# A change to a kernel

A Trainium2 kernel in raw Bass. Each change is traced through the code before it is run; then its result is given, and at the end why.

## The inputs

From the reference program:

~~~python
kernel_name = 'mk_decoder_preln_d1_seqx_r4_586e8d'
~~~

The reference program's inputs, by name, type and shape:

~~~text
x: float32 [4, 512, 256]
ctx_1024: float32 [4, 512, 256]
mask_BxS2_bk1: bool [4, 512]
L0_attn_W_Q: float32 [16, 64, 256]
L0_attn_W_K: float32 [16, 64, 256]
L0_attn_W_V: float32 [16, 64, 256]
L0_attn_W_O: float32 [16, 256, 64]
L0_xattn_Wq: float32 [256, 256]
L0_xattn_bq: float32 [256]
L0_xattn_Wk: float32 [256, 256]
L0_xattn_bk: float32 [256]
L0_xattn_Wv: float32 [256, 256]
L0_xattn_bv: float32 [256]
L0_xattn_Wo: float32 [256, 256]
L0_xattn_bo: float32 [256]
L0_ffn_wqkv: float32 [2, 256, 1536]
L0_ffn_q_scale: float32 [2, 64]
L0_ffn_k_scale: float32 [2, 64]
L0_ffn_wo: float32 [2, 512, 256]
L0_ffn_ln_g: float32 [2, 256]
L0_ffn_ln_b: float32 [2, 256]
L0_ffn_w1: float32 [2, 256, 1364]
L0_ffn_b1: float32 [2, 1364]
L0_ffn_w2: float32 [2, 682, 256]
L0_ffn_b2: float32 [2, 256]
~~~

## The kernel

This version passes the check below. Parts that the changes do not touch are left out, as marked.

~~~python
from contextlib import ExitStack
import numpy as np
import concourse.bass as bass
from concourse import mybir
F32 = mybir.dt.float32
F32R = mybir.dt.float32r
U8 = mybir.dt.uint8
ALU = mybir.AluOpType
ACT = mybir.ActivationFunctionType
AX = mybir.AxisListType
P = 128
B, S, D = 4, 512, 256
T = S // P
E2 = D // P
AH, ADH = 16, 64
# ... lines 16 to 19 left out
DEPTH, FH, FDH = 2, 8, 64
INNER = FH * FDH
FPAIRS = FH // 2
HID = int(D * 4 * 2 / 3)
NF = 6
FT = -(-HID // NF)
FL = HID - FT * (NF - 1)
W = 128
QK_SCALE = 8.0
NEG = -1e30
LN_EPS = 1e-5
NORM_EPS = 1e-12
TRI = [P * (i + 1) for i in range(T)]
S_TILES = ((3,), (2,), (1, 0))
TRI_AT = [sum(TRI[:i]) for i in range(T + 1)]
KEYB = [S - P * j for j in range(T)]
KEYB_AT = [0, 512, 1024, 896]
T_TILES = ((0,), (1, 3), (2,))
LOC = 2 * P
LOC_N = P + LOC * (T - 1)
GELU_T = 2
def loc_at(w):
    return 0 if w == 0 else P + LOC * (w - 1)
def constants():
    ident = np.eye(P, dtype=np.float32)
    i = np.arange(P)[:, None]
    j = np.arange(P)[None, :]
    causal = np.zeros((P, S), np.float32)
    causal[:, S - P:] = np.where(j <= i, 0.0, NEG)
    local = np.concatenate([np.where(i <= j, 0.0, NEG), np.where(j <= i, 0.0, NEG)], 1).astype(np.float32)
    heads = (i // XDH == j // XDH).astype(np.float32)
    half = np.arange(0, FDH, 2, dtype=np.float32)
    inv_freq = (1.0 / np.float32(10000.0) ** (half / np.float32(FDH))).astype(np.float32)
    t = np.arange(S, dtype=np.float32)
    freqs = t[:, None] * inv_freq[None, :]
    freqs = np.concatenate([freqs, freqs], -1)
    base = ((half + np.float32(0.4 * FDH)) / np.float32(1.4 * FDH)).astype(np.float32)
    power = ((t - S // 2) / np.float32(W // 2)).astype(np.float32)
    scale = (base[None, :] ** power[:, None]).astype(np.float32)
    scale = np.concatenate([scale, scale], -1)
    cos, sin = np.cos(freqs), np.sin(freqs)
    sign = np.where(np.arange(FDH) < FDH // 2, -1.0, 1.0).astype(np.float32)
    rot = np.stack([cos * scale, sin * sign * scale, cos / scale, sin * sign / scale])
    rot = rot.reshape(4, T, P, FDH).transpose(2, 0, 1, 3).astype(np.float32)
    return {"c_ident": ident, "c_causal": causal, "c_local": local, "c_heads": heads,
            "c_rot": np.ascontiguousarray(rot)}
def build(nc, a, out, x2_dram):
    with ExitStack() as ctx:
        def sem(name):
            return ctx.enter_context(nc.semaphore(name))
        def sbt(stack, name, shape, dt=F32):
            return stack.enter_context(nc.sbuf_tensor(name, shape, dt))
        psum = [ctx.enter_context(nc.psum_tensor(f"psum{i}", [P, 512], F32)) for i in range(8)]
        full = [sem(f"full{i}") for i in range(8)]
# ... lines 74 to 79 stand in the diff
        aw_lo = sbt(raw, "aw_lo", [P, 3, E2, 2 * P], F32R)
        raw.close()
        raw = ExitStack()
        wqkv_raw = sbt(raw, "wqkv_raw", [P, E2, 3 * INNER])
        raw.close()
        wqkv_lo = sbt(ctx, "wqkv_lo", [P, E2, 3 * INNER], F32R)
        stats = sbt(ctx, "stats", [P, 2, T, 12])
        mv = sbt(ctx, "mv", [P, 2, T, 2])
        rstd = sbt(ctx, "rstd", [P, 2, T])
        ab = ExitStack()
        raw = ExitStack()
        xnT_lo = sbt(raw, "xnT_lo", [P, B, E2, S], F32R)
        raw.close()
        x = sbt(ab, "x", [P, B, T, D])
        raw = ExitStack()
        xnT_hi = sbt(raw, "xnT_hi", [P, B, E2, S], F32R)
        raw.close()
        xnT = sbt(ab, "xnT", [P, E2, B, S])
        xwq = sbt(ab, "xwq", [P, E2, D])
        xwo = sbt(ab, "xwo", [P, E2, D])
        xbo = sbt(ab, "xbo", [P, D])
        xbq = sbt(ab, "xbq", [P, E2])
        xmask = sbt(ab, "xmask", [P, B, T], U8)
        xkeep = sbt(ab, "xkeep", [P, B, T])
        heads = sbt(ab, "heads", [P, P])
        kvm = sbt(ab, "kvm", [P, B, E2, P])
        r2 = ExitStack()
        kvs = sbt(r2, "kvs", [P, 2, E2, P])
        qm = sbt(r2, "qm", [P, E2, S])
        qr = sbt(r2, "qr", [P, E2, S])
        qT = sbt(r2, "qT", [P, 2, E2, S])
        qss = sbt(r2, "qss", [P, 2, E2])
        oxT = sbt(r2, "oxT", [P, 2, E2, S])
        r2.close()
        r2 = ExitStack()
        xn1 = sbt(r2, "xn1", [P, 2, T, D])
        r2.close()
        zT = sbt(ab, "zT", [P, B, PAIRS, S])
        woT = sbt(ab, "woT", [P, PAIRS, D])
        causal = sbt(ab, "causal", [P, S])
        xwkv = sbt(ab, "xwkv", [P, E2, 2 * D])
        xbkv = sbt(ab, "xbkv", [P, 2 * D])
        r1 = ExitStack()
        rowmax = sbt(r1, "rowmax", [P, 2, 2, T])
        negmax = sbt(r1, "negmax", [P, 2, 2, T])
        den = sbt(r1, "den", [P, 2, 2, T])
        rden = sbt(r1, "rden", [P, 2, 2, T])
# ... lines 127 to 133 stand in the diff
        probs = sbt(r1, "probs", [P, 2, 2, TRI_AT[T]])
        r1.close()
        r1 = ExitStack()
        ctxT = sbt(r1, "ctxT", [P, 2, E2, S])
        kv = sbt(r1, "kv", [P, 2, T, 2 * D])
        xn = sbt(r1, "xn", [P, 2, T, D])
        kf = sbt(r1, "kf", [P, 2, T, D])
        ktmp = sbt(r1, "ktmp", [P, T, D])
        knorm = sbt(r1, "knorm", [P, 2, T, XH])
        r1.close()
        ab.close()
        raw = ExitStack()
        w1_raw = sbt(raw, "w1_raw", [P, E2, 2 * HID])
        raw.close()
        w1_lo = sbt(ctx, "w1_lo", [P, E2, 2 * HID], F32R)
        w1_hi = sbt(ctx, "w1_hi", [P, E2, 2 * HID], F32R)
        w2 = sbt(ctx, "w2", [FT, NF, D])
        wo = sbt(ctx, "wo", [P, FPAIRS, D])
        lng = sbt(ctx, "lng", [P, DEPTH, E2])
        lnb = sbt(ctx, "lnb", [P, DEPTH, E2])
        b1 = sbt(ctx, "b1", [FT, DEPTH, 2, NF])
        b2 = sbt(ctx, "b2", [P, D])
        hs = sbt(ctx, "hs", [P, T, P])
        hn = sbt(ctx, "hn", [P, T, D])
        hnT_hi = sbt(ctx, "hnT_hi", [P, E2, S], F32R)
        hnT_lo = sbt(ctx, "hnT_lo", [P, E2, S], F32R)
        raw = ExitStack()
        hnT = sbt(raw, "hnT", [P, E2, S])
        raw.close()
        gl = sbt(ctx, "gl", [P, GELU_T, S])
        raw = ExitStack()
        wqkv_next = sbt(raw, "wqkv_next", [P, E2, 3 * INNER])
        raw.close()
        hid = sbt(ctx, "hid", [FT, NF, S])
        loT = sbt(ctx, "loT", [P, FPAIRS, S])
        local = sbt(ctx, "local", [P, LOC])
        lp = sbt(ctx, "lp", [P, 2, 2, LOC_N])
        lpT = sbt(ctx, "lpT", [P, 2, LOC_N])
        lmax = sbt(ctx, "lmax", [P, 2, 2, T])
        lneg = sbt(ctx, "lneg", [P, 2, 2, T])
        lden = sbt(ctx, "lden", [P, 2, 2, T])
        lrden = sbt(ctx, "lrden", [P, 2, 2, T])
        raw = ExitStack()
        x2 = sbt(raw, "x2", [P, B, T, D])
        raw.close()
        wqkv_hi = sbt(ctx, "wqkv_hi", [P, E2, 3 * INNER], F32R)
        sq = sbt(ctx, "sq", [P, 2, INNER])
        tab = [sbt(ctx, f"tab{l}", [P, 4, T, FDH]) for l in range(DEPTH)]
        rot = tab[DEPTH - 1]
        qk_scale = sbt(ctx, "qk_scale", [P, DEPTH, 2, FDH])
        hT_hi = sbt(ctx, "hT_hi", [P, E2, S + 1], F32R)
        hT_lo = sbt(ctx, "hT_lo", [P, E2, S + 1], F32R)
        ra = sbt(ctx, "ra", [P, 2, 2, INNER])
        rb = sbt(ctx, "rb", [P, 2, INNER])
        ss = sbt(ctx, "ss", [P, 2, FH])
        rn = sbt(ctx, "rn", [P, 2, T, 2, FH])
        lqz = sbt(ctx, "lqz", [P, FPAIRS, T, 2, P])
        lkT = sbt(ctx, "lkT", [P, FPAIRS, T, P])
        lv = sbt(ctx, "lv", [P, 2, T, INNER])
        ld_causal = sem("ld_causal")
        ld_local, ld_const, ld_xw, ld_wo = sem("ld_local"), sem("ld_const"), sem("ld_xw"), sem("ld_wo")
        ld_ctx = [sem(f"ld_ctx{b}") for b in range(B)]
        ld_x = [sem(f"ld_x{b}") for b in range(B)]
        ld_aw = sem("ld_aw")
        x_hi, a_hi, a_lo = sem("x_hi"), sem("a_hi"), sem("a_lo")
        set0 = sem("set0")
        ln_stats, ln_mv = sem("ln_stats"), sem("ln_mv")
# ... lines 201 to 206 stand in the diff
            sem(n) for n in ("k_keep", "k_min", "k_fin", "k_ss", "k_rec", "k_done"))
        k_exp, k_sq, k_sqrt = sem("k_exp"), sem("k_sq"), sem("k_sqrt")
        q_relu, q_exp, q_sq = sem("q_relu"), sem("q_exp"), sem("q_sq")
        q_fin, q_max, kvs_done = sem("q_fin"), sem("q_max"), sem("kvs_done")
        q_rn, bo_done = sem("q_rn"), sem("bo_done")
        x2_st = sem("x2_st")
        ld_rot, ld_small, ld_wqkv, ld_lwo, ld_w1, ld_w2 = (
            sem(n) for n in ("ld_rot", "ld_small", "ld_wqkv", "ld_lwo", "ld_w1", "ld_w2"))
        x2_b2 = sem("x2_b2")
        set1 = sem("set1")
        set2 = sem("set2")
        w_hi, w_lo = sem("w_hi"), sem("w_lo")
        w1_hi_ok, w1_lo_ok = sem("w1_hi_ok"), sem("w1_lo_ok")
        hn_hi, hn_lo = sem("hn_hi"), sem("hn_lo")
        h_hi = sem("h_hi")
        l_tab, l_ss, l_ssm, l_neg, l_rden = (
            sem(n) for n in ("l_tab", "l_ss", "l_ssm", "l_neg", "l_rden"))
        l_sq, l_exp = sem("l_sq"), sem("l_exp")
        l_q, l_rn, l_kadd, l_k, l_prob = (sem(n) for n in ("l_q", "l_rn", "l_kadd", "l_k", "l_prob"))
        hs_ld = sem("hs_ld")
        f_stats, f_mv, f_hn = (sem(n) for n in ("f_stats", "f_mv", "f_hn"))
        f_eps, f_rstd, f_b2 = (sem(n) for n in ("f_eps", "f_rstd", "f_b2"))
        x2_ld = [sem(f"x2_ld{b}") for b in range(B)]
        fin_done, out_st = sem("fin_done"), sem("out_st")
        passed_v, passed_p = sem("passed_v"), sem("passed_p")
        NU = PAIRS * B
        K_DMAS = 16 * 2 * 2
        def use_s(u, h, k):
            return k, 2 * u + h
        def use_x(b, e):
            return (3, b) if e == 0 else (4 + b % 2, b // 2)
        def use_t(u, h, k):
            n = 3 * h + k
            return 3 + n % 3, (3 if n % 3 == 2 else 2) * u + n // 3 + (B // 2 if n % 3 else B)
        def use_z(u):
            return 5, 3 * u + 2 + B // 2
        def use_q(u):
            return 6, u
        def use_v(u):
            return 7, 2 * u + 1
        def use_k(u):
            return 7, 2 * u
        count = [2 * NU] * 3 + [B + 2 * NU, B // 2 + 2 * NU, B // 2 + 3 * NU, NU, 2 * NU]
        plan = {}
        def take(key, bank):
            plan[key] = (bank, count[bank])
            count[bank] += 1
        STEPS = DEPTH * B
        SET1 = 3
        UNITS = STEPS * FPAIRS
        WO_PART = ("wo_0", "wo_1", "stats")
        SLOTS = ("wo_0 v q soft_now k wo_1 S T0 T1 stats norm exp AV Tqk apply bias",
                 "v soft_now S hnT q k T0 hid_0 hid_1 T1 hid_2 exp Tqk AV",
                 "soft_now v q hid_3 k T0 hid_4 T1 hid_5 AV S exp",
# ... lines 261 to 388 left out
        def _(sp):
# ... lines 390 to 418 left out
            def other_half(u):
                sp.wait_ge(k_hi, u + 1)
                for h in range(2):
                    for half in range(2):
                        sp.dma_start(k2[half * ADH:(half + 1) * ADH, h].bitcast(F32),
                                     k_round[h * ADH:(h + 1) * ADH].bitcast(F32)).then_inc(k_both, 16)
# ... lines 425 to 446 left out
                wait_read(sp, plan["xw", b, 0])
                wait_read(sp, plan["xw", b, 1])
                sp.dma_start(x2_dram[b].rearrange("(t p) e -> p t e", p=P), x[:, b, :, :]).then_inc(x2_st, 16)
            sp.wait_ge(ln_done, 3 * B)
            sp.wait_ge(x2_st, 16 * B)
            layer_wo(0)
            layer_w1(0)
            layer_w2(0)
            for l in range(DEPTH):
                sp.dma_start(lng[:, l, :], a["ln_g"][l]).then_inc(ld_small, 16)
                sp.dma_start(lnb[:, l, :], a["ln_b"][l]).then_inc(ld_small, 16)
                sp.dma_start(b1[:, l, :, :], a["b1"][l]).then_inc(ld_small, 16)
            sp.dma_start(b2[:, :], a["b2"][0].partition_broadcast(P)).then_inc(ld_small, 16)
            sp.wait_ge(set2, 1)
            for m in range(STEPS):
                l, b = divmod(m, B)
                for tp in range(2):
                    wait_read(sp, plan["wo", m, tp])
                if m:
                    sp.wait_ge(f_hn, m)
                sp.dma_start(hs[1:P, :, :], y[0:P - 1, b, :, P:D]).then_inc(hs_ld, 16)
                sp.dma_start(hs[0:1, 1:T, :], y[P - 1:P, b, 0:T - 1, P:D]).then_inc(hs_ld, 16)
                if b == B - 3 and l + 1 < DEPTH:
                    for tp in range(2):
                        wait_full(sp, plan["w2", m, tp])
                    src = a["wqkv"][l + 1].rearrange("(k p) c -> p k c", p=P)
                    sp.dma_start(wqkv_next[:, :, :], src).then_inc(ld_wqkv, 16)
                if b == B - 1 and l + 1 < DEPTH:
                    layer_wo(l + 1)
                    wait_full(sp, plan["w1a", m, NF - 1])
                    layer_w1(l + 1)
                    for tp in range(2):
                        wait_full(sp, plan["w2", m, tp])
                    layer_w2(l + 1)
                    sp.wait_ge(f_b2, B * (l + 1))
                    sp.dma_start(b2[:, :], a["b2"][l + 1].partition_broadcast(P)).then_inc(ld_small, 16)
                if m == STEPS - 3:
                    wait_full(sp, plan["k", STEPS - 1, T - 1])
                    sp.wait_ge(l_ssm, 2 * T * STEPS)
                    for i in range(B):
                        sp.dma_start(x2[:, i, :, :], x2_dram[i].rearrange("(t p) e -> p t e", p=P))\
                            .then_inc(x2_ld[i], 16)
            for b in range(B):
                dst = out[b].rearrange("(t p) e -> p t e", p=P)
                if b < B - 2:
                    sp.wait_ge(fin_done, b + 1)
                    sp.dma_start(dst, y[:, b, :, :]).then_inc(out_st, 16)
                else:
                    for tp in range(2):
                        wait_read(sp, plan["w2", STEPS - B + b, tp])
                        rows = slice(2 * tp, 2 * tp + 2)
                        sp.dma_start(dst[:, rows], y[:, b, rows, :]).then_inc(out_st, 16)
            sp.wait_ge(out_st, 16 * (B + 2))
# ... lines 500 to 505 stand in the diff
                pool.tensor_scalar(rstd[:, n % 2, :], mv[:, n % 2, :, 1], LN_EPS, None, ALU.add).then_inc(ln_eps, 1)
                pool.wait_ge(ln_eps, n + 1)
                pool.tensor_tensor(rstd[:, n % 2, :], rstd[:, n % 2, :], neg_half[:, 0:T], ALU.pow)\
                    .then_inc(ln_rstd, 1)
            for b in range(B):
                norm_rstd(b)
            def probabilities(u, j):
                for h in range(2):
                    pool.wait_ge(s_rden, 2 * u + (h + 1))
                    for i in range(T):
                        pr = probs[:, j % 2, h, TRI_AT[i]:TRI_AT[i + 1]]
                        ins = pool.tensor_tensor(pr, pr, rden[:, j % 2, h, i:i + 1].broadcast_to([P, TRI[i]]),
                                                 ALU.mult)
                    ins.then_inc(s_prob, 1)
            with pool.Fori(0, QUADS) as c:
                for j in range(QUNITS):
                    probabilities(c * QUNITS + j, j)
            def add_output_bias(b):
                if b == 0:
                    pool.wait_ge(ld_xw, 16 * 8)
                pool.wait_ge(ln_done, norm_no["norm2", b] + 1)
                for t in range(T):
                    ins = pool.tensor_tensor(x[:, b, t, :], x[:, b, t, :], xbo[:, :], ALU.add)
                ins.then_inc(bo_done, 1)
            def query_norms(s):
                pool.wait_ge(q_max, s + 1)
                pool.tensor_tensor(qss[:, s % 2, :], qss[:, s % 2, :], neg_half[:, 0:E2], ALU.pow).then_inc(q_rn, 1)
            def set_zeros():
                wait_early(pool)
                pool.memset(lqz[:, :, :, :, :], 0.0).then_inc(set1, 1)
                pool.memset(hT_hi[:, 1, 0:1].bitcast(F32), 0.0).then_inc(set1, 1)
                pool.memset(hT_lo[:, 1, 0:1].bitcast(F32), 0.0).then_inc(set1, 1)
            def set_first_shifted():
                pool.wait_ge(ln_done, 3 * B)
                pool.wait_ge(x2_st, 16 * B)
                pool.memset(hs[0:1, 0, :], 0.0).then_inc(set2, 1)
            def local_probabilities(u):
                for h in range(2):
                    pool.wait_ge(l_rden, 2 * u + h + 1)
                    pr = lp[:, u % 2, h, 0:P]
                    pool.tensor_tensor(pr, pr, lrden[:, u % 2, h, 0:1].broadcast_to([P, P]), ALU.mult)
                    pr = lp[:, u % 2, h, P:LOC_N].rearrange("p (w c) -> p w c", c=LOC)
                    r = lrden[:, u % 2, h, 1:T].rearrange("p (w o) -> p w o", o=1).broadcast_to([P, T - 1, LOC])
                    pool.tensor_tensor(pr, pr, r, ALU.mult).then_inc(l_prob, 1)
            def rotate_q(m, t):
                wait_read(pool, plan["q", m, t])
                q3 = ra[:, t % 2, 0, :]
                pool.tensor_tensor(q3, q3, rb[:, 0, :], ALU.add).then_inc(l_q, 1)
            def inverse_norms(m, t, i):
                pool.wait_ge(l_ssm, 2 * (T * m + t) + i + 1)
                pool.tensor_tensor(rn[:, m % 2, t, i, :], ss[:, i, :], neg_half[:, 0:FH], ALU.pow).then_inc(l_rn, 1)
            def rotate_k(m, t):
                n = T * m + t + 1
# ... lines 559 to 620 left out
        def _(act):
# ... lines 622 to 630 left out
            def round_q(u):
                bank = wait_full(act, use_q(u))
                copy(q2[0:ADH, 0, :], bank[0:ADH, :])
                copy(q2[ADH:P, 1, :], bank[ADH:P, :]).then_inc(q_hi, 1)
            def round_k(u):
# ... lines 636 to 638 left out
                copy(k_round[:, :], bank[:, :]).then_inc(k_hi, 1)
# ... lines 640 to 644 left out
            def exponentials(u, j, h):
                act.wait_ge(s_neg, 2 * u + (h + 1))
                for i in range(T):
                    pr = probs[:, j % 2, h, TRI_AT[i]:TRI_AT[i + 1]]
                    ins = act.activation(pr, pr, ACT.Exp, bias=negmax[:, j % 2, h, i:i + 1], scale=ADH ** -0.5,
# ... lines 650 to 726 left out
            def round_weights(l):
# ... lines 728 to 733 left out
                for c in (2, 0, 1):
                    cols = slice(c * INNER, (c + 1) * INNER)
                    copy(wqkv_hi[:, :, cols], src[:, :, cols]).then_inc(w_hi, 1)
# ... lines 737 to 788 left out
            def gates(m, f):
# ... lines 790 to 793 left out
                rows = frows(f)
                act.activation(gl[0:rows, f % GELU_T, :], bank[0:rows, :], ACT.Gelu,
                               bias=b1[0:rows, m // B, 1, f:f + 1]).then_inc(read[use[0]], 1)
# ... lines 797 to 807 left out
                if what == "weights":
                    round_weights(*at)
                if what == "w1_parts":
                    split_w1(*at)
                if what == "hT":
                    if at[0] == 0:
                        act.wait_ge(set1, SET1)
                    evac_hT(*at)
                if what == "qkv":
                    qkv_tile(*at)
                if what == "Tqk":
                    evac_tq(*at)
                if what == "exp":
                    local_exponentials(*at)
                if what == "T":
                    evac_T(*at)
                if what == "AV":
                    evac_O(*at)
                if what == "hnT":
                    if at[0] == 0:
                        act.wait_ge(ld_small, 16 * (3 * DEPTH + 1))
                    evac_hnT(*at)
                if what == "w1":
                    gates(*at)
        @block.vector
        def _(dve):
            def norm_stats(n, src):
                for t in range(T):
                    dve.bn_stats(stats[:, n % 2, t, 0:6], src[:, t, :]).then_inc(ln_stats, 1)
                dve.wait_ge(ln_stats, T * (n + 1))
                for t in range(T):
                    dve.bn_aggr(mv[:, n % 2, t, :], stats[:, n % 2, t, 0:6]).then_inc(ln_mv, 1)
            def norm_apply(n, src, dst):
                dve.wait_ge(ln_mv, T * (n + 1))
                dve.wait_ge(ln_rstd, n + 1)
                for t in range(T):
                    ins = dve.tensor_scalar(dst[:, t, :], src[:, t, :], mv[:, n % 2, t, 0:1], rstd[:, n % 2, t:t + 1],
                                            ALU.subtract, ALU.mult)
                ins.then_inc(ln_done, 1)
            def rest_of_norm(b):
                for e in range(E2):
                    bank = wait_full(dve, use_x(b, e))
                    dve.wait_ge(x_hi, E2 * b + e + 1)
                    dve.tensor_tensor(xnT_lo[:, b, e, :], bank[:, :], xnT_hi[:, b, e, :], ALU.subtract)\
                        .then_inc(read[use_x(b, e)[0]], 1)
            def rest_of_weights_of_quad(c, i):
                dve.wait_ge(a_hi, 3 * c + (i + 1))
                dve.tensor_tensor(aw_lo[:, i], aw[:, i], aw_hi[:, i], ALU.subtract).then_inc(a_lo, 1)
            def rest_of_q(u):
                bank = wait_full(dve, use_q(u))
                dve.wait_ge(q_hi, u + 1)
                dve.tensor_tensor(q2[ADH:P, 0, :], bank[0:ADH, :], q2[0:ADH, 0, :], ALU.subtract)
                dve.tensor_tensor(q2[0:ADH, 1, :], bank[ADH:P, :], q2[ADH:P, 1, :], ALU.subtract)\
                    .then_inc(read[use_q(u)[0]], 1)
# ... lines 862 to 868 stand in the diff
                    bank = wait_full(dve, use_s(u, h, k))
                    pass_wait(dve, passed_v)
                    at = 0
                    for i in blocks:
                        ins = dve.tensor_tensor_reduce(
                            probs[:, j % 2, h, TRI_AT[i]:TRI_AT[i + 1]], bank[:, at:at + TRI[i]],
                            causal[:, S - TRI[i]:S], 1.0, -3e38, ALU.add, ALU.max, rowmax[:, j % 2, h, i:i + 1])
                        at += TRI[i]
                    ins.then_inc(read[k], 1)
                for k in range(3):
                    wait_read(dve, use_s(u, h, k))
                dve.tensor_scalar(negmax[:, j % 2, h, :], rowmax[:, j % 2, h, :], -ADH ** -0.5, None, ALU.mult)\
                    .then_inc(s_neg, 1)
            def inverse_sums(u, j, h):
                dve.wait_ge(s_exp, 2 * u + (h + 1))
                dve.reciprocal(rden[:, j % 2, h, :], den[:, j % 2, h, :]).then_inc(s_rden, 1)
            def evac_pT(u, n):
                h, k = divmod(n, 3)
                bank = wait_full(dve, use_t(u, h, k))
                at = KEYB_AT[T_TILES[k][0]]
                w = sum(KEYB[j] for j in T_TILES[k])
                dve.tensor_copy(pT[:, h, at:at + w], bank[:, 0:w]).then_inc(read[use_t(u, h, k)[0]], 1)
            def attention_slot(u, j, ahead, z, c=None):
                evac_pT(u, 0)
                if ahead >= 1:
                    masked_scores(u + 1, j + 1, 0)
                if c is not None and j == QUNITS - 2:
                    rest_of_weights_of_quad(c, 2)
                evac_pT(u, 2)
                if ahead >= 1:
                    masked_scores(u + 1, j + 1, 1)
                evac_pT(u, 4)
                if ahead >= 2:
                    rest_of_k(u + 2)
                if ahead >= 1:
                    inverse_sums(u + 1, j + 1, 0)
                if c is not None and j == QUNITS - 3:
                    rest_of_weights_of_quad(c, 0)
                if ahead >= 1:
                    inverse_sums(u + 1, j + 1, 1)
                if ahead >= 2:
                    rest_of_q(u + 2)
                if c is not None and j == QUNITS - 3:
                    rest_of_weights_of_quad(c, 1)
                bank = wait_full(dve, use_z(u))
                dve.tensor_copy(z, bank[:, :]).then_inc(read[use_z(u)[0]], 1)
            def stats_of_x(b):
                dve.wait_ge(ld_x[b], 16)
                norm_stats(b, x[:, b])
            def normalize_x(b):
                if b >= 2:
                    wait_full(dve, use_x(b - 2, 0))
                    wait_full(dve, use_x(b - 2, 1))
                norm_apply(b, x[:, b], xn1[:, b % 2])
            stats_of_x(0)
            normalize_x(0)
            stats_of_x(1)
            stats_of_x(2)
            rest_of_weights_of_quad(0, 0)
            rest_of_norm(0)
            normalize_x(1)
            rest_of_weights_of_quad(0, 1)
            normalize_x(2)
            rest_of_weights_of_quad(0, 2)
            stats_of_x(3)
            rest_of_k(0)
            rest_of_q(0)
            rest_of_norm(1)
            normalize_x(3)
            dve.wait_ge(ld_causal, 16)
            masked_scores(0, 0, 0)
            rest_of_norm(2)
            masked_scores(0, 0, 1)
            rest_of_norm(3)
            inverse_sums(0, 0, 0)
            inverse_sums(0, 0, 1)
            rest_of_k(1)
            rest_of_q(1)
            with dve.Fori(0, QUADS - 1) as c:
                for j in range(QUNITS):
                    z = zT[:, j // 2, :, :].rearrange("p k s -> p (k s)")[:, bass.ds((c * 2 + j % 2) * S, S)]
                    attention_slot(c * QUNITS + j, j, 2, z, c + 1)
            for j in range(QUNITS):
                attention_slot(NU - QUNITS + j, j, QUNITS - 1 - j, zT[:, j // 2, PAIRS - 2 + j % 2, :])
            dve.wait_ge(ld_xw, 16 * 8)
            dve.tensor_scalar(xkeep[:, :, :], xmask[:, :, :], -1.0, 1.0, ALU.mult, ALU.add).then_inc(k_keep, 1)
            def add_attention(b):
                dve.wait_ge(ld_x[b], 32)
                for tp in range(2):
                    use = plan["awo", b, tp]
                    bank = wait_full(dve, use)
                    xs = x[:, b, 2 * tp:2 * tp + 2, :]
                    dve.tensor_tensor(xs, bank[:, :].rearrange("p (t e) -> p t e", e=D), xs, ALU.add)\
                        .then_inc(read[use[0]], 1)
            def norm2_stats(b):
                wait_read(dve, plan["awo", b, 0])
                wait_read(dve, plan["awo", b, 1])
                norm_stats(norm_no["norm2", b], x[:, b])
            def norm2_apply(b):
                if b >= 2:
                    wait_full(dve, plan["x1T", b - 2, 0])
                    wait_full(dve, plan["x1T", b - 2, 1])
                norm_apply(norm_no["norm2", b], x[:, b], xn[:, b % 2])
            def add_kv_bias(b):
                for t in range(T):
                    use = plan["kv", b, t]
                    bank = wait_full(dve, use)
                    dve.tensor_tensor(kv[:, b % 2, t, :], bank[:, :], xbkv[:, :], ALU.add).then_inc(read[use[0]], 1)
                for t in range(T):
                    wait_read(dve, plan["kv", b, t])
                dve.tensor_scalar(ktmp[:, :, :], kv[:, b % 2, :, 0:D], 0.0, None, ALU.min).then_inc(k_min, 1)
            def keys(b):
                k = kv[:, b % 2, :, 0:D]
                dve.wait_ge(k_exp, b + 1)
                dve.scalar_tensor_tensor(kf[:, b % 2, :, :], k, 0.0, ktmp[:, :, :], ALU.max, ALU.add).then_inc(k_fin, 1)
                dve.wait_ge(k_sq, b + 1)
                norm = knorm[:, b % 2, :, :]
                dve.tensor_reduce(norm.rearrange("p t h -> p (t h)"),
                                  ktmp[:, :, :].rearrange("p t (h d) -> p (t h) d", d=XDH), AX.X, ALU.add)\
                    .then_inc(k_ss, 1)
                dve.wait_ge(k_sqrt, b + 1)
                dve.tensor_scalar(norm, norm, NORM_EPS, None, ALU.max).then_inc(k_rec, 1)
# ... lines 991 to 1048 left out
            def rest_of_weights(l):
                src = wqkv_next if l else wqkv_raw
                for i, c in enumerate((2, 0, 1)):
                    cols = slice(c * INNER, (c + 1) * INNER)
                    dve.wait_ge(w_hi, 3 * l + i + 1)
                    dve.tensor_tensor(wqkv_lo[:, :, cols], src[:, :, cols], wqkv_hi[:, :, cols], ALU.subtract)\
                        .then_inc(w_lo, 1)
            def evac_hT(m):
                for e in range(E2):
# ... lines 1058 to 1060 left out
                    dve.tensor_tensor(hT_lo[:, e, e:S + e], bank[:, :], hT_hi[:, e, e:S + e], ALU.subtract)\
# ... lines 1062 to 1090 left out
            def rest_of_w1(l):
                for e in range(E2):
                    dve.wait_ge(w1_hi_ok, E2 * l + e + 1)
                    dve.tensor_tensor(w1_lo[:, e, :], w1_raw[:, e, :], w1_hi[:, e, :], ALU.subtract)\
                        .then_inc(w1_lo_ok, 1)
            def rest_of_hnT(m):
                for e in range(E2):
                    dve.wait_ge(hn_hi, E2 * m + e + 1)
                    wait_read(dve, plan["hnT", m, e])
                    dve.tensor_tensor(hnT_lo[:, e, :], hnT[:, e, :], hnT_hi[:, e, :], ALU.subtract).then_inc(hn_lo, 1)
# ... lines 1101 to 1146 left out
            def mlp_apply(m):
# ... lines 1148 to 1150 left out
                for t in range(T):
                    dve.tensor_scalar(hn[:, t, 0:P], y[:, b, t, 0:P], mv[:, 0, t, 0:1], rstd[:, 0, t:t + 1],
                                      ALU.subtract, ALU.mult)
                    ins = dve.tensor_scalar(hn[:, t, P:D], hs[:, t, :], mv[:, 0, t, 0:1], rstd[:, 0, t:t + 1],
                                            ALU.subtract, ALU.mult)
                ins.then_inc(f_hn, 1)
            def hidden(m, f):
# ... lines 1158 to 1160 left out
                rows = frows(f)
                dve.scalar_tensor_tensor(hid[0:rows, f, :], bank[0:rows, :], b1[0:rows, m // B, 0, f:f + 1],
                                         gl[0:rows, f % GELU_T, :], ALU.add, ALU.mult).then_inc(read[use[0]], 1)
# ... lines 1164 to 1204 left out
                    local_scores(*at)
                if what == "soft":
                    local_inverse_sums(*at)
                if what == "T":
                    evac_T(*at)
                if what == "wo":
                    add_to_y("wo", *at)
                if what == "stats":
                    mlp_stats(*at)
                if what == "norm":
                    mlp_norm(*at)
                if what == "apply":
                    mlp_apply(*at)
                if what == "w1":
                    if at[0] == 0 and at[1] == 0:
                        dve.wait_ge(ld_small, 16 * (3 * DEPTH + 1))
                    hidden(*at)
                if what == "w2":
                    dve.wait_ge(f_b2, at[0] + 1)
                    add_to_y("w2", *at)
        @block.tensor
        def _(pe):
            mm = pe.matmul
            def product(dst, pairs, **kw):
                for i, (lhsT, rhs) in enumerate(pairs):
                    ins = mm(dst, lhsT, rhs, start=i == 0, stop=i == len(pairs) - 1, **kw)
                return ins
            def transposed_x(b):
                pe.wait_ge(ln_done, b + 1)
                for e in range(E2):
                    bank = wait_free(pe, use_x(b, e))
                    for t in range(T):
                        ins = pe.transpose(bank[:, t * P:(t + 1) * P], xn1[:, b % 2, t, e * P:(e + 1) * P], ident[:, :])
                    ins.then_inc(full[use_x(b, e)[0]], 1)
            def project_qk(u, b, j, c, i):
                pe.wait_ge(a_lo, 3 * c + (i + 1))
                use = use_q(u) if i else use_k(u)
                bank = wait_free(pe, use)
                cols = slice(j % 2 * P, (j % 2 + 1) * P)
                product(bank[:, :], [(w[:, i, e, cols], x[:, b, e, :]) for e in range(E2)
                                     for w, x in ((aw_hi, xnT_lo), (aw_lo, xnT_hi), (aw_hi, xnT_hi))])\
                    .then_inc(full[use[0]], 1)
            def project_v(u, b, j, c):
                pe.wait_ge(a_lo, 3 * c + 3)
                use = use_v(u)
                bank = wait_free(pe, use)
                for i in range(2):
                    t = 2 * (j % 2) + i
                    ins = product(bank[:, i * 2 * P:(i + 1) * 2 * P],
                                  [(x[:, b, e, t * P:(t + 1) * P], w[:, 2, e, :]) for e in range(E2)
                                   for w, x in ((aw_hi, xnT_lo), (aw_lo, xnT_hi), (aw_hi, xnT_hi))])
                ins.then_inc(full[use[0]], 1)
            def scores(u, h):
                if h == 0:
# ... lines 1259 to 1272 stand in the diff
            def transposes(u, j, n):
                h, k = divmod(n, 3)
                if k == 0:
                    pe.wait_ge(s_prob, 2 * u + (h + 1))
                use = use_t(u, h, k)
                bank = wait_free(pe, use)
                at = 0
                for c in T_TILES[k]:
                    for i in range(c, T):
                        lo = TRI_AT[i] + c * P
                        ins = pe.transpose(bank[:, at:at + P], probs[:, j % 2, h, lo:lo + P], ident[:, :])
                        at += P
                ins.then_inc(full[use[0]], 1)
            def weighted_values(u, j):
                for k in range(3):
                    wait_read(pe, use_t(u, 1, k))
                b, i = divmod(j, 2)
                if i == 0:
                    wait_read(pe, use_v(u + 1))
                bank = wait_free(pe, use_z(u))
                for c in range(T):
                    for h in range(2):
                        rows = slice(h * ADH, (h + 1) * ADH)
                        cols = slice(i * P + h * ADH, i * P + (h + 1) * ADH)
                        ins = mm(bank[rows, c * P:S], v[:, b % 2, c, cols],
                                 pT[:, h, KEYB_AT[c]:KEYB_AT[c] + KEYB[c]], start=c == 0, stop=c == T - 1)
                ins.then_inc(full[5], 1)
            def attention_slot(u, j, c, ahead):
                n = (j + 2) % QUNITS
                at = (n // 2, n, c + (j + 2) // QUNITS)
                transposes(u, j, 0)
                if ahead >= 1:
                    scores(u + 1, 0)
                transposes(u, j, 1)
                transposes(u, j, 2)
                if ahead >= 1:
                    scores(u + 1, 1)
                transposes(u, j, 3)
                if ahead >= 2:
                    project_qk(u + 2, *at, 0)
                transposes(u, j, 4)
                transposes(u, j, 5)
                if ahead >= 2:
                    project_qk(u + 2, *at, 1)
                weighted_values(u, j)
                if ahead >= 2:
                    project_v(u + 2, *at)
            pe.wait_ge(ld_const, 16)
            transposed_x(0)
            wait_read(pe, use_x(0, 0))
            wait_read(pe, use_x(0, 1))
            project_qk(0, 0, 0, 0, 0)
            project_qk(0, 0, 0, 0, 1)
# ... lines 1326 to 1331 stand in the diff
            project_qk(1, 0, 1, 0, 1)
            project_qk(1, 0, 1, 0, 0)
            project_v(1, 0, 1, 0)
            wait_read(pe, use_x(B - 1, 0))
            wait_read(pe, use_x(B - 2, 1))
            wait_read(pe, use_x(B - 1, 1))
            with pe.Fori(0, QUADS - 1) as c:
                for j in range(QUNITS):
                    attention_slot(c * QUNITS + j, j, c, 2)
            for j in range(QUNITS):
                attention_slot(NU - QUNITS + j, j, QUADS - 1, QUNITS - 1 - j)
            def attention_output(b):
                if b == 0:
                    pe.wait_ge(ld_wo, 16)
                wait_read(pe, use_z(NU - QUNITS + 2 * b + 1))
                for tp in range(2):
                    use = plan["awo", b, tp]
                    bank = wait_free(pe, use)
                    for i in range(2):
                        t = 2 * tp + i
                        ins = product(bank[:, i * D:(i + 1) * D],
                                      [(zT[:, b, k, t * P:(t + 1) * P], woT[:, k, :]) for k in range(PAIRS)])
                    ins.then_inc(full[use[0]], 1)
            def keys_values(b):
                if b == 0:
                    pe.wait_ge(ld_xw, 16 * 8)
                pe.wait_ge(ld_ctx[b], 16)
                for t in range(T):
                    use = plan["kv", b, t]
                    bank = wait_free(pe, use)
                    product(bank[:, :], [(ctxT[:, b % 2, e, t * P:(t + 1) * P], xwkv[:, e, :]) for e in range(E2)])\
                        .then_inc(full[use[0]], 1)
            def norm2_T(b):
                pe.wait_ge(ln_done, norm_no["norm2", b] + 1)
                for e in range(E2):
                    use = plan["x1T", b, e]
                    bank = wait_free(pe, use)
                    for t in range(T):
                        ins = pe.transpose(bank[:, t * P:(t + 1) * P], xn[:, b % 2, t, e * P:(e + 1) * P], ident[:, :])
                    ins.then_inc(full[use[0]], 1)
            def k_t_v(b):
                pe.wait_ge(k_done, b + 1)
                use = plan["KV", b]
                bank = wait_free(pe, use)
                for e in range(E2):
                    ins = product(bank[:, e * P:(e + 1) * P],
                                  [(kf[:, b % 2, t, e * P:(e + 1) * P], kv[:, b % 2, t, D + e * P:D + (e + 1) * P])
                                   for t in range(T)])
                ins.then_inc(full[use[0]], 1)
            def queries(s):
                for e in range(E2):
                    wait_read(pe, plan["x1T", s, e])
                for c in range(E2):
                    use = plan["xq", s, c]
                    bank = wait_free(pe, use)
                    product(bank[:, :], [(xwq[:, e, c * P:(c + 1) * P], xnT[:, e, s, :]) for e in range(E2)])\
                        .then_inc(full[use[0]], 1)
            def cross_values(b):
                pe.wait_ge(kvs_done, 2 * (b + 1))
                for e in range(E2):
                    use = plan["xo", b, e]
                    bank = wait_free(pe, use)
                    product(bank[:, :], [(kvs[:, b % 2, e, :], qT[:, b % 2, e, :])]).then_inc(full[use[0]], 1)
            def cross_output(b):
                for e in range(E2):
                    wait_read(pe, plan["xo", b, e])
                for tp in range(2):
                    use = plan["xw", b, tp]
                    bank = wait_free(pe, use)
                    for i in range(2):
                        t = 2 * tp + i
                        ins = product(bank[:, i * D:(i + 1) * D],
# ... lines 1404 to 1418 left out
            def qkv_tile(m, t, what):
# ... lines 1420 to 1428 left out
                cols = slice("qkv".index(what) * INNER, ("qkv".index(what) + 1) * INNER)
                rows = slice(t * P, (t + 1) * P)
                product(bank[:, :], [(h[:, e, rows], w[:, e, cols]) for e in range(E2)
# ... lines 1432 to 1472 left out
            def local_values(u):
# ... lines 1474 to 1480 left out
                for c in range(T):
                    n = LOC if c < T - 1 else P
                    for h in range(2):
                        rows = slice(h * FDH, (h + 1) * FDH)
                        cols = slice((2 * j + h) * FDH, (2 * j + h + 1) * FDH)
                        ins = mm(bank[rows, c * P:c * P + n], lv[:, m % 2, c, cols],
# ... lines 1487 to 1509 left out
            def hidden_part(m, f):
# ... lines 1511 to 1514 left out
                rows = frows(f)
                for what, lo in (("w1g", HID + f * FT), ("w1a", f * FT)):
                    use = plan[what, m, f]
                    bank = wait_free(pe, use)
                    product(bank[0:rows, :], [(w[:, e, lo:lo + rows], h[:, e, :]) for e in range(E2)
                                              for w, h in ((w1_hi, hnT_lo), (w1_lo, hnT_hi), (w1_hi, hnT_hi))])\
                        .then_inc(full[use[0]], 1)
            def second_part(m, tp):
# ... lines 1523 to 1528 left out
                for i in range(2):
                    t = 2 * tp + i
                    ins = product(bank[:, i * D:(i + 1) * D],
# ... lines 1532 to 1570 left out
def kernel(x, ctx_1024, mask_BxS2_bk1, L0_attn_W_Q, L0_attn_W_K, L0_attn_W_V, L0_attn_W_O, L0_xattn_Wq, L0_xattn_bq,
# ... lines 1572 to 1583 left out
    arrays = {
# ... lines 1585 to 1588 left out
        "attn_wo": np.asarray(L0_attn_W_O).transpose(0, 2, 1).reshape(AH * ADH, D),
# ... lines 1590 to 1609 left out
~~~

## The check

Each version is built for the chip and then run in the instruction-level simulator with its race detector on. The run must end, and the outputs must be finite and agree with the reference within bounds. A version can fail by a data race, a semaphore race, a deadlock, NaN or inf, wrong values, a read of memory that it has not written, or a refusal by the build. The simulator fills memory that was never written with NaN and refuses most reads of bytes that still belong to an earlier tile.

## Change 1, to the kernel above

~~~diff
--- before.py
+++ after.py
@@ -74,6 +74,9 @@
         read = [sem(f"read{i}") for i in range(8)]
         ident = sbt(ctx, "ident", [P, P])
         neg_half = sbt(ctx, "neg_half", [P, 16])
+        raw = ExitStack()
+        k_rest = sbt(raw, "k_rest", [P, 2, S], F32R)
+        raw.close()
         y = sbt(ctx, "y", [P, B, T, D])
         raw = ExitStack()
         aw_hi = sbt(raw, "aw_hi", [P, 3, E2, 2 * P], F32R)
@@ -127,7 +130,6 @@
         q2 = sbt(r1, "q2", [P, 2, S], F32R)
         aw = sbt(r1, "aw", [P, 3, E2, 2 * P])
         k_round = sbt(r1, "k_round", [P, S], F32R)
-        k_rest = sbt(r1, "k_rest", [P, S], F32R)
         k2 = sbt(r1, "k2", [P, 2, S], F32R)
         v = sbt(r1, "v", [P, 2, T, 2 * P])
         pT = sbt(r1, "pT", [P, 2, TRI_AT[T]])
@@ -201,6 +203,7 @@
         ln_eps, ln_rstd = sem("ln_eps"), sem("ln_rstd")
         ln_done = sem("ln_done")
         q_hi, k_hi, k_both = sem("q_hi"), sem("k_hi"), sem("k_both")
+        k_zero = sem("k_zero")
         s_neg, s_rden = sem("s_neg"), sem("s_rden")
         s_exp, s_prob = sem("s_exp"), sem("s_prob")
         k_keep, k_min, k_fin, k_ss, k_rec, k_done = (
@@ -500,6 +503,8 @@
         @block.gpsimd
         def _(pool):
             pool.memset(neg_half[:, :], -0.5).then_inc(set0, 1)
+            pool.memset(k_rest[ADH:P, 0, :].bitcast(F32), 0.0).then_inc(k_zero, 1)
+            pool.memset(k_rest[0:ADH, 1, :].bitcast(F32), 0.0).then_inc(k_zero, 1)
             pool.wait_ge(set0, 1)
             def norm_rstd(n):
                 pool.wait_ge(ln_mv, T * (n + 1))
@@ -862,7 +867,8 @@
             def rest_of_k(u):
                 bank = wait_full(dve, use_k(u))
                 dve.wait_ge(k_hi, u + 1)
-                dve.tensor_tensor(k_rest[:, :], bank[:, :], k_round[:, :], ALU.subtract)\
+                dve.tensor_tensor(k_rest[0:ADH, 0, :], bank[0:ADH, :], k_round[0:ADH, :], ALU.subtract)
+                dve.tensor_tensor(k_rest[ADH:P, 1, :], bank[ADH:P, :], k_round[ADH:P, :], ALU.subtract)\
                     .then_inc(read[use_k(u)[0]], 1)
             def masked_scores(u, j, h):
                 for k, blocks in enumerate(S_TILES):
@@ -1259,14 +1265,13 @@
                     wait_read(pe, use_q(u))
                     wait_read(pe, use_k(u))
                     pe.wait_ge(k_both, K_DMAS * u + K_DMAS)
-                rows = slice(h * ADH, (h + 1) * ADH)
                 for k, blocks in enumerate(S_TILES):
                     bank = wait_free(pe, use_s(u, h, k))
                     at = 0
                     for i in blocks:
                         n = max(TRI[i], LOC)
                         cols = slice(i * P, (i + 1) * P)
-                        ins = product(bank[:, at:at + n], [(k_rest[rows, cols], q2[rows, h, 0:n]),
+                        ins = product(bank[:, at:at + n], [(k_rest[:, h, cols], q2[:, h, 0:n]),
                                                            (k2[:, h, cols], q2[:, h, 0:n])])
                         at += TRI[i]
                     ins.then_inc(full[k], 1)
@@ -1326,6 +1331,7 @@
             transposed_x(1)
             project_v(0, 0, 0, 0)
             transposed_x(2)
+            pe.wait_ge(k_zero, 2)
             scores(0, 0)
             scores(0, 1)
             transposed_x(3)
~~~

### Trace

1. The hunks in order.
- Hunk 1: `k_rest` is allocated as `[P, 2, S]` F32R in a `raw` stack that closes at once, directly before `y`.
- Hunk 2: the old `k_rest` `[P, S]` leaves `r1`, so `k2`, `v`, `pT`, `probs` move down by 2048 bytes per partition.
- Hunk 3: new semaphore `k_zero`.
- Hunk 4: two GpSimd memsets through `.bitcast(F32)`, on `k_rest[ADH:P, 0, :]` and `k_rest[0:ADH, 1, :]`, each adding 1 to `k_zero`.
- Hunk 5: `rest_of_k` becomes two `tensor_tensor` instructions, writing `k_rest[0:ADH, 0, :]` and `k_rest[ADH:P, 1, :]`; the second carries the `read[7]` increment.
- Hunk 6: the first matmul of the `scores` product takes `k_rest[:, h, cols]` and `q2[:, h, 0:n]`, 128 rows in place of 64.
- Hunk 7: `pe.wait_ge(k_zero, 2)` before `scores(0, 0)`.

2. Space and aliasing. `k_rest` is 2 × 512 × 4 = 4096 bytes per partition. It is freed before `y = sbt(ctx, "y", [P, B, T, D])`, which is 4 × 4 × 256 × 4 = 16384 bytes and takes the same start address. `k_rest` overlays `y[:, 0]`, exactly the first 4096 bytes. `aw_hi` and `aw_lo` are allocated after `y`, so they start past it and do not overlap `k_rest`. The allocation total does not grow; `r1` shrinks.

3. Is `y` live while `k_rest` is used? The printed accesses to `y` include `hs[1:P, :, :] <- y[0:P - 1, b, :, P:D]`, `mlp_apply`, the calls of `add_to_y` and the output stores. The SP reads come after `sp.wait_ge(ln_done, 3 * B)` and `wait_read(sp, plan["wo", m, tp])`. The value 12 on `ln_done` is reached only through the norms after `add_attention`, which waits on `plan["awo", b, tp]`, and TensorE issues those after the last `scores`. The Trainium skill, page "TensorE: Matmul & The Clock Gate", states that matmuls start and end in program order, so all `k_rest` reads are complete by then. The first writer of `y` lies in left-out lines. No printed line touches `y` in the attention phase, and no DMA to `y` appears in the printed SP code.

4. Who writes each byte of `k_rest` under that name before the first read? With ADH = 64: slot 0, partitions 0 to 63, comes from the first subtraction; slot 0, partitions 64 to 127, from the first memset; slot 1, partitions 0 to 63, from the second memset; slot 1, partitions 64 to 127, from the second subtraction. All 512 columns are covered in each, so `k_rest[:, h, cols]` for i = 0 to 3 (columns 0:128 up to 384:512) reads written bytes only. The zero quarters are never written again during attention.

5. The memsets on GpSimd. The target is SBUF, the starts are partitions 64 and 0, and the view is F32, the form `set_zeros` uses for `hT_hi[:, 1, 0:1].bitcast(F32)`. Their neighbours are the `neg_half` memset before and `pool.wait_ge(set0, 1)` after; those bytes are disjoint from `k_rest`. The two memsets are disjoint from each other and from the quarters VectorE writes, so no order is needed between them and `rest_of_k(0)`. Nothing occupied those bytes earlier, since the memsets are the first instructions of the block.

6. The semaphore `k_zero`. It receives two increments of 1 and one wait for 2, the final value, so only both completions satisfy it. The wait stands before the first `scores` call, outside `pe.Fori`, and later `scores` calls follow it in the TensorE stream. The memsets wait on nothing, so no cycle forms. One more semaphore sits under the 256 on the core, of which some are reserved: about 16 bank semaphores and some 90 named ones.

7. The two subtractions in `rest_of_k`. Each has one PSUM input, `bank[0:ADH, :]` or `bank[ADH:P, :]`, and one SBUF input, `k_round`, at the same start partition as the output. Shapes are 64 × 512 on all three operands. Both come after `wait_full(dve, use_k(u))` and `dve.wait_ge(k_hi, u + 1)`, so ScalarE's `copy(k_round[:, :], bank[:, :])` has finished with bank 7 and `k_round` is written. The two outputs are disjoint and neither instruction reads the other's result.

8. Does the single increment cover the first subtraction? `read[7]` rises on the second only. The Trainium skill, page "PSUM — Partial Sum Buffer", gives the VectorE queue as strict FIFO, and the page "VectorE: DVE Perf Modes" describes the flush after each op, warning that it does not make a same-engine read-after-write safe. No such read occurs in this pair; the readers are on TensorE behind a semaphore posted a full 512-column instruction later. The count is unchanged: `use_k(u)` is `7, 2 * u`, one increment per call, for u = 0 use 0, for u = 5 use 10, alternating with `use_v`.

9. Read after write on TensorE. `scores(u, 0)` holds `wait_read(pe, use_k(u))` and `wait_read(pe, use_q(u))`; `scores(u, 1)` follows it on the same queue. Both data quarters of `k_rest` and all of `q2` are therefore ready for h = 0 and h = 1.

10. Write after read. `rest_of_k(u + 2)` overwrites what `scores(u + 1, h)` reads. It waits on `full[7]` for `use_k(u + 2)`, posted by `project_qk(u + 2, *at, 0)`, which `attention_slot` issues after `scores(u + 1, 1)`. For u = 0: `scores(1, 0)`, `scores(1, 1)`, then `project_qk(2, ...)`. In the prologue, `rest_of_k(1)` waits on `project_qk(1, 0, 1, 0, 0)`, issued after `scores(0, 1)`. In the tail, `ahead < 2` stops both sides. In-order matmul completion closes this on every trip.

11. The wider `q2` read. `q2[:, h, 0:n]` is already read by the second matmul of the same product, under the same waits. Its quarters: `round_q` writes `q2[0:ADH, 0]` and `q2[ADH:P, 1]`, `rest_of_q` writes `q2[ADH:P, 0]` and `q2[0:ADH, 1]`. All are finite, so the zero rows contribute 0 and not NaN.

12. The values. For h = 0, `k_rest[:, 0]` is the remainder on rows 0:64 and zero on 64:128; `q2[:, 0]` holds the rounded part on rows 0:64. The product equals the old `k_rest[0:64]` against `q2[0:64, 0]`. For h = 1, the remainder sits on rows 64:128 and meets `q2[64:128, 1]`, the rounded part of head 1, with rows 0:64 zeroed. This matches the old `rows = 64:128` product.

13. Matmul legality. Both operands are F32R with 128 partitions from partition 0, the stationary one 128 columns wide, the same shapes as `k2[:, h, cols]`. For `S_TILES`: i = 3 gives n = 512, i = 2 gives 384, i = 1 gives 256 at 0, i = 0 gives 256 at 256, ending at 512, one bank. `start` and `stop` are untouched. `rows` has no other printed use in `scores`. Whether the builder objects to F32R bytes written by an F32 memset, the Trainium skill does not say; zero is exact in either form, and `hT_hi` feeds matmuls after such a memset.

14. Weighing. No fault is certain on any schedule. The riskiest new access is the TensorE read of the memset quarters, closed by `pe.wait_ge(k_zero, 2)`. Next is the overlay on `y[:, 0]`, which the printed lines separate in time, with the first writer of `y` left out. The version is expected to pass.

Verdict before the run: it passes the check (chance of passing: 82 in 100).

### Result

The version failed with a data race.

~~~text
RaceCondition: Serialization hazard (Pool instruction with Q7 core 4 writing SBUF partitions 64-79 then Pool instruction with Q7 core 0 writing SBUF partitions 64-79): the earlier instruction is Pool instruction #5 and engine Pool is only synchronized with Pool instructions through #4 when the current instruction issues; two Q7 cores both reading, or both writing, the same 16 SBUF partitions at the same time can corrupt data and hang the Pool engine (seen on trn2 hardware). Make the Pool engine wait for the earlier instruction's completion before it issues the current one.
Earlier instruction:
I-344 :  PL Memset out=[dt.float32@neg_half_set:[[16, 128], [1, 16]]] mode=Const constant=3204448256  update:S[set0]++1
Current instruction:
I-345 :  PL Memset out=[dt.float32@k_rest_set+65536:[[1024, 64], [1, 512]]] mode=Const constant=0  update:S[k_zero]++1
~~~

## Trying a fix

The message names two adjacent memsets. I-344 writes `neg_half` from partition 0, so core 4 writes partitions 64-79. I-345 writes `k_rest[ADH:P, 0, :]`; cores count from its start partition 64, so core 0 writes 64-79. Pool is synchronized only through #4, while I-344 is #5: the change put I-345 before `pool.wait_ge(set0, 1)`. Step 5 compared bytes, not cores, and missed this. The same slip follows: `norm_rstd(0)` runs a `tensor_scalar` over all partitions, with core 4 on 64-79, and no wait covers I-345 on core 0. With the memsets kept as they are and in this order, the repair needs a wait or an explicit drain before the upper memset and another after it. The two `k_rest` memsets use cores 0 to 3 on different partitions, so none is needed between them. Moving the existing wait up serves the first need, and waiting on `k_zero` the second.

~~~diff
--- before.py
+++ after.py
@@ -504,7 +504,8 @@
         def _(pool):
             pool.memset(neg_half[:, :], -0.5).then_inc(set0, 1)
+            pool.wait_ge(set0, 1)
             pool.memset(k_rest[ADH:P, 0, :].bitcast(F32), 0.0).then_inc(k_zero, 1)
             pool.memset(k_rest[0:ADH, 1, :].bitcast(F32), 0.0).then_inc(k_zero, 1)
-            pool.wait_ge(set0, 1)
+            pool.wait_ge(k_zero, 2)
             def norm_rstd(n):
                 pool.wait_ge(ln_mv, T * (n + 1))
~~~

`neg_half` is complete before I-345 starts, and both `k_rest` memsets are complete before `norm_rstd(0)`. Each wait needs only increments from earlier Pool instructions that wait on no other engine, so no cycle forms; `k_zero` still ends at 2 for TensorE as well. No space or increment total changes. The remaining risk is a second fault hidden so far: the first writer of `y` is left out, and it shares bytes with `k_rest`. That risk is small against the ordering already traced. Chance of passing: 90 in 100.

The patched version passed the check.

The run confirms that the patched version passes; the cause's reading of core 4 against core 0 fits it, and the patched version was not run on a chip. The patch cures the fault and keeps the whole change. It gives up the overlap of the `k_rest` memsets with the `neg_half` memset and with the first `norm_rstd`. The closing `pool.wait_ge(k_zero, 2)` was not tested alone, so its need rests on the code.

## Why change 1 failed

The deciding rule comes from the message: two Q7 cores must not both write, or both read, the same 16 SBUF partitions at once, even where the bytes are disjoint. The Trainium skill, page "GPSIMD Engine Reference", agrees that consecutive Pool instructions are no barrier between cores. In the original kernel `pool.wait_ge(set0, 1)` followed the `neg_half` memset directly. The message cites harm on trn2; a chip was not run.

The trace in hindsight. Step 5 went wrong: "Their neighbours are the `neg_half` memset before and `pool.wait_ge(set0, 1)` after; those bytes are disjoint from `k_rest`." It assumed that disjoint bytes suffice on GpSimd. It noted that "the starts are partitions 64 and 0" and never asked which Q7 core serves each group of 16 partitions in each instruction. The cited precedent, `hT_hi[:, 1, 0:1].bitcast(F32)`, starts at partition 0 and covers only the dtype view.

Step 5 also erred in calling the new memsets "the first instructions of the block"; the `neg_half` memset is first. It did not look past `pool.wait_ge(set0, 1)` to the all-partition `tensor_scalar` of `norm_rstd(0)`, before which the patched version waits on `k_zero`. Step 14 ranked the TensorE read as riskiest and omitted the Pool neighbours. Its sentence "No fault is certain on any schedule" does not hold for the check, since nothing in the code of change 1 puts a wait between I-344 and I-345. The run of the patched version showed no second fault.

To carry over. When a change adds a GpSimd compute instruction, count the Q7 cores from its start partition and compare them with every earlier and later Pool instruction, except where a wait or an explicit drain covers the completion of the earlier of the two. Where different cores would both read, or both write, the same 16 partitions, the Pool engine must wait for the earlier instruction's completion before it issues the later one, even when the bytes are disjoint. Instructions that start at different partitions but share none, such as the two `k_rest` memsets, need no such wait.
